# A change to a kernel

A Trainium2 kernel in Tile. Each change is traced through the code before it is run; then its result is given, and at the end why.

## The inputs

From the reference program:

~~~python
kernel_name = 'mk_flamingo_gated_d1_seqx_r4_b375f2'
~~~

The reference program's inputs, by name, type and shape:

~~~text
x: float32 [4, 512, 512]
ctx_1024: float32 [4, 512, 256]
g_xattn: float32 [1]
g_ffn: float32 [1]
L0_xattn_in_proj_w: float32 [512, 256]
L0_xattn_conv_w: float32 [512, 4]
L0_xattn_conv_b: float32 [512]
L0_xattn_x_proj_w: float32 [48, 512]
L0_xattn_dt_proj_w: float32 [512, 16]
L0_xattn_dt_proj_b: float32 [512]
L0_xattn_A_log: float32 [512, 16]
L0_xattn_D: float32 [512]
L0_ffn_W1: float32 [7, 512, 512]
L0_ffn_Wg: float32 [7, 512, 512]
L0_ffn_W2: float32 [7, 512, 512]
L0_ffn_Ws1: float32 [512, 512]
L0_ffn_Wsg: float32 [512, 512]
L0_ffn_Ws2: float32 [512, 512]
L0_ffn_gate_w: float32 [512, 7]
L0_ffn_gate_b: float32 [7]
L0_ffn_biases: float32 [7]
~~~

## The kernel

This version passes the check below. Lines that stand in the diff are not repeated here, as marked.

~~~python
from contextlib import ExitStack
import concourse.bass as bass
import concourse.tile as tile
from concourse import mybir
from concourse.bass import ts
from concourse.masks import make_identity
from concourse._compat import with_exitstack
F32 = mybir.dt.float32
AF = mybir.ActivationFunctionType
ALU = mybir.AluOpType
AX = mybir.AxisListType
PSUM = bass.MemoryType.PSUM
DRAM = bass.MemoryType.DRAM
P = 128
NS = 16
DR = 16
DCONV = 4
NE = 7
TOPK = 3
EPS = 1e-5
NG = 2
I32 = mybir.dt.int32
CW, CB, DTB, DD, AL = 0, 4, 5, 6, 7
NPAR = 7 + NS
@with_exitstack
def gated_ssm_moe(
    ctx: ExitStack,
    tc: tile.TileContext,
    x: bass.AP,
    ctxT: bass.AP,
    g: bass.AP,
    in_wT: bass.AP,
    par: bass.AP,
    x_wT: bass.AP,
    dt_wT: bass.AP,
    w1: bass.AP,
    wg: bass.AP,
    w2: bass.AP,
    ws1: bass.AP,
    wsg: bass.AP,
    ws2: bass.AP,
    gate_w: bass.AP,
    gate_bb: bass.AP,
    out: bass.AP,
):
    nc = tc.nc
    B, L, D = x.shape
    NC = D // P
    NK = ctxT.shape[1] // P
    NX = DR + 2 * NS
    NFULL = L * TOPK // P + 1
    NSLOT = (L * TOPK + NE * (P - 1)) // P
    const = ctx.enter_context(tc.tile_pool(name="const", bufs=1))
    one = ctx.enter_context(tc.tile_pool(name="one", bufs=1))
    two = ctx.enter_context(tc.tile_pool(name="two", bufs=2))
    store = ctx.enter_context(tc.tile_pool(name="store", bufs=1, space=DRAM))
    wpool = ctx.enter_context(tc.tile_pool(name="weights", bufs=2))
    small = ctx.enter_context(tc.tile_pool(name="small", bufs=2))
    dram = ctx.enter_context(tc.tile_pool(name="dram", bufs=2, space=DRAM))
    ps_h = ctx.enter_context(tc.tile_pool(name="ps_h", bufs=1, space=PSUM))
    ps_o = ctx.enter_context(tc.tile_pool(name="ps_o", bufs=1, space=PSUM))
# ... lines 62 to 69 stand in the diff
    nc.sync.dma_start(x_w, x_wT.rearrange("(c p) k -> p c k", p=P))
    dt_w = const.tile([DR, D], F32, tag="dt_w", name="dt_w")
# ... lines 72 to 83 stand in the diff
        nc.gpsimd.memset(tie[:, e, 0:e], 1.0)
    before = const.tile([P, P], F32, tag="before", name="before")
    nc.gpsimd.memset(before, 1.0)
    nc.gpsimd.affine_select(
        before, before, pattern=[[1, P]], compare_op=ALU.is_gt, fill=0.0, base=0, channel_multiplier=-1
    )
    every = const.tile([P, P], F32, tag="every", name="every")
    nc.gpsimd.memset(every, 1.0)
    full_at = const.tile([P, NC], F32, tag="full_at", name="full_at")
    nc.gpsimd.iota(full_at, pattern=[[P, NC]], base=0, channel_multiplier=0,
                   allow_small_or_imprecise_dtypes=True)
    slot_no = const.tile([P, NSLOT], F32, tag="slot_no", name="slot_no")
    nc.gpsimd.iota(slot_no, pattern=[[1, NSLOT]], base=0, channel_multiplier=0,
                   allow_small_or_imprecise_dtypes=True)
# ... lines 98 to 271 stand in the diff
        bj = bp.unsqueeze(2).to_broadcast(full)
        be = bp.unsqueeze(3).to_broadcast(full)
        nc.vector.tensor_tensor(gt, bj, be, ALU.is_gt)
        nc.vector.tensor_tensor(eq, bj, be, ALU.is_equal)
        nc.vector.tensor_tensor(eq, eq, tie.unsqueeze(1).to_broadcast(full), ALU.mult)
# ... lines 277 to 296 stand in the diff
        nc.vector.tensor_tensor(
            filled,
            off[:, NC, :].unsqueeze(2).to_broadcast([P, NE, NC]),
            full_at.unsqueeze(1).to_broadcast([P, NE, NC]),
            ALU.is_gt,
        )
        tiles = tile_("tiles", [NE])
        nc.vector.tensor_reduce(tiles, filled, AX.X, ALU.add)
        upto = tile_("upto", [NE])
        nc.vector.tensor_tensor_scan(upto, every[:, 0:NE], tiles, 0.0, ALU.mult, ALU.add)
        nc.vector.tensor_tensor(tiles, upto, tiles, ALU.subtract)
        pos = tile_("pos", [NC, NE])
        nc.vector.tensor_tensor(pos, pc[:, 0], off[:, 0:NC, :], ALU.add)
# ... lines 310 to 333 stand in the diff
            slot_no.unsqueeze(2).to_broadcast([P, NSLOT, NE]),
            upto.unsqueeze(1).to_broadcast([P, NSLOT, NE]),
            ALU.is_ge,
        )
        expert = tile_("expert", [NSLOT])
        nc.vector.tensor_reduce(expert, past, AX.X, ALU.add)
# ... lines 340 to 473 stand in the diff
    import concourse.tile as _tile
    from concourse import mybir as _mybir
    from concourse.bass_utils import run_bass_kernel_spmd as _run
    a = {k: _np.asarray(v) for k, v in inputs.items()}
    pre = "L0_xattn_"
    nch = a[pre + "D"].shape[0]
    col = lambda v: v.reshape(nch, -1)
    par = _np.concatenate(
        [col(a[pre + k]) for k in ("conv_w", "conv_b", "dt_proj_b", "D", "A_log")], axis=1
    )
    par = par.reshape(nch // P, P, NPAR).transpose(1, 0, 2)
    f = "L0_ffn_"
    ins = [
        ("x", a["x"]),
        ("ctxT", a["ctx_1024"].transpose(0, 2, 1)),
        ("g", _np.stack([a["g_xattn"], a["g_ffn"]], axis=1)),
        ("in_wT", a[pre + "in_proj_w"].T),
        ("par", par),
        ("x_wT", a[pre + "x_proj_w"].T),
        ("dt_wT", a[pre + "dt_proj_w"].T),
        ("w1", a[f + "W1"]), ("wg", a[f + "Wg"]), ("w2", a[f + "W2"]),
        ("ws1", a[f + "Ws1"]), ("wsg", a[f + "Wsg"]), ("ws2", a[f + "Ws2"]),
        ("gate_w", a[f + "gate_w"]),
        ("gate_bb", _np.concatenate([a[f + "gate_b"], a[f + "biases"]])[None, :]),
    ]
    nc = _bacc.Bacc("TRN2", target_bir_lowering=False, num_devices=1)
    arrays, args = {}, []
    for name, v in ins:
        v = _np.ascontiguousarray(v)
        arrays[f"in_{name}_dram"] = v
        args.append(
            nc.dram_tensor(f"in_{name}_dram", v.shape, _mybir.dt.from_np(v.dtype), kind="ExternalInput").ap()
        )
    args.append(nc.dram_tensor("out_0_dram", a["x"].shape, _mybir.dt.float32, kind="ExternalOutput").ap())
    with _tile.TileContext(nc) as tc:
        gated_ssm_moe(tc, *args)
    r = _run(nc, [arrays], core_ids=[0])
    return r.results[0]["out_0_dram"]
~~~

## The check

Each version is built for the chip and then run in the instruction-level simulator with its race detector on. The run must end, and the outputs must be finite and agree with the reference within bounds. A version can fail by a data race, a semaphore race, a deadlock, NaN or inf, wrong values, a read of memory that it has not written, or a refusal by the build. The simulator fills memory that was never written with NaN and refuses most reads of bytes that still belong to an earlier tile. Tile gives a tile its slot at its first write; tiles of one tag take their slots in the order in which the code first writes them, while other ready work may be reordered; a deadlock over slots is found when the kernel is built.

## Change 1, to the kernel above

~~~diff
--- before.py
+++ after.py
@@ -62,8 +62,18 @@
     ps_t = ctx.enter_context(tc.tile_pool(name="ps_t", bufs=2, space=PSUM))
     ps_s = ctx.enter_context(tc.tile_pool(name="ps_s", bufs=1, space=PSUM))
     ps_a = ctx.enter_context(tc.tile_pool(name="ps_a", bufs=2, space=PSUM))
+    ctx.enter_context(tc.manual_schedule())
     in_w = const.tile([P, NK, D], F32, tag="in_w", name="in_w")
     nc.sync.dma_start(in_w, in_wT.rearrange("(k p) e -> p k e", p=P))
+    def load_ctx(b):
+        cT = one.tile([P, NK, L], F32, tag="cT", name=f"cT_{b}")
+        nc.sync.dma_start(cT, ctxT[b].rearrange("(k p) l -> p k l", p=P))
+        return cT
+    def load_x(b):
+        xx = two.tile([P, NC, D], F32, tag="xx", name=f"xx_{b}")
+        nc.sync.dma_start(xx, x[b].rearrange("(c p) d -> p c d", p=P))
+        return xx
+    ctxs, xxs = {0: load_ctx(0)}, {}
     pr = const.tile([P, NC, NPAR], F32, tag="pr", name="pr")
     nc.sync.dma_start(pr, par)
     x_w = const.tile([P, NC, NX], F32, tag="x_w", name="x_w")
@@ -72,12 +82,18 @@
     nc.sync.dma_start(dt_w, dt_wT)
     gs = const.tile([P, 2], F32, tag="gs", name="gs")
     nc.sync.dma_start(gs, g.to_broadcast([P, 2]))
+    xxs[0] = load_x(0)
     gw = const.tile([P, NC, NE], F32, tag="gw", name="gw")
-    gbb = const.tile([P, 2, NE], F32, tag="gbb", name="gbb")
+    nc.sync.dma_start(gw, gate_w.rearrange("(c p) e -> p c e", p=P))
+    gb = const.tile([NE, 1], F32, tag="gb", name="gb")
+    nc.sync.dma_start(gb, gate_bb[:, 0:NE].rearrange("o e -> e o"))
+    bias = const.tile([P, NE], F32, tag="bias", name="bias")
+    nc.sync.dma_start(bias, gate_bb[:, NE : 2 * NE].to_broadcast([P, NE]))
+    between = const.tile([P, 1], F32, tag="between", name="between")
+    mhalf = const.tile([P, NC], F32, tag="mhalf", name="mhalf")
+    nc.gpsimd.memset(mhalf, -0.5)
     ident = const.tile([P, P], F32, tag="ident", name="ident")
     make_identity(nc, ident)
-    mhalf = const.tile([P, NC], F32, tag="mhalf", name="mhalf")
-    nc.gpsimd.memset(mhalf, -0.5)
     tie = const.tile([P, NE, NE], F32, tag="tie", name="tie")
     nc.gpsimd.memset(tie, 0.0)
     for e in range(1, NE):
@@ -98,174 +114,192 @@
     choice = const.tile([P, TOPK], F32, tag="choice", name="choice")
     nc.gpsimd.iota(choice, pattern=[[1, TOPK]], base=0, channel_multiplier=0,
                    allow_small_or_imprecise_dtypes=True)
-    xs = store.tile([NSLOT * P, D], F32, tag="xs", name="xs")
+    xs = [store.tile([NSLOT * P, D], F32, tag=f"xs{k}", name=f"xs{k}") for k in range(2)]
     ys = store.tile([NSLOT * P, D], F32, tag="ys", name="ys")
     empty = two.tile([P, D], F32, tag="xn", bufs=NC, name="empty")
     nc.gpsimd.memset(empty, 0.0)
-    nc.scalar.dma_start(
-        xs.rearrange("(i p) d -> p i d", p=P), empty.unsqueeze(1).to_broadcast([P, NSLOT, D])
-    )
-    nc.scalar.dma_start(
-        ys[NFULL * P :, :].rearrange("(i p) d -> p i d", p=P),
-        empty.unsqueeze(1).to_broadcast([P, NSLOT - NFULL, D]),
-    )
+    def clear():
+        for dst, n in ((xs[0], 0), (ys, NFULL), (xs[1], 0)):
+            nc.sync.dma_start(
+                dst[n * P :, :].rearrange("(i p) d -> p i d", p=P),
+                empty.unsqueeze(1).to_broadcast([P, NSLOT - n, D]),
+            )
     tg = const.tile([P, 2], F32, tag="tg", name="tg")
     nc.scalar.activation(tg, gs, AF.Tanh)
     a_neg = const.tile([P, NC, NS], F32, tag="a_neg", name="a_neg")
     nc.scalar.activation(a_neg, pr[:, :, AL : AL + NS], AF.Exp)
-    nc.vector.tensor_scalar(a_neg, a_neg, -1.0, None, ALU.mult)
-    def norm_stats(xx, what):
-        st = small.tile([P, NC, 6], F32, tag="st", name=f"st_{what}")
-        mv = small.tile([P, NC, 2], F32, tag=f"mv{what[0]}", name=f"mv_{what}")
-        for c in range(NC):
-            nc.vector.bn_stats(st[:, c, :], xx[:, c, :])
-            nc.vector.bn_aggr(mv[:, c, :], st[:, c, :])
+    def stats(st, mv, xx, c):
+        nc.vector.bn_stats(st[:, c, :], xx[:, c, :])
+        nc.vector.bn_aggr(mv[:, c, :], st[:, c, :])
+    def row_scale(mv, what):
         ve = small.tile([P, NC], F32, tag="ve", name=f"ve_{what}")
         nc.vector.tensor_scalar(ve, mv[:, :, 1], EPS, None, ALU.add)
         rstd = small.tile([P, NC], F32, tag=f"rstd{what[0]}", name=f"rstd_{what}")
         nc.gpsimd.tensor_tensor(rstd, ve, mhalf, ALU.pow)
-        return mv, rstd
-    def load(b):
-        cT = one.tile([P, NK, L], F32, tag="cT", name=f"cT_{b}")
-        nc.sync.dma_start(cT, ctxT[b].rearrange("(k p) l -> p k l", p=P))
-        xx = two.tile([P, NC, D], F32, tag="xx", name=f"xx_{b}")
-        nc.sync.dma_start(xx, x[b].rearrange("(c p) d -> p c d", p=P))
-        return cT, xx
-    def ssm(b, cT, xx, done):
-        mv, rstd = norm_stats(xx, f"z_{b}")
-        nmr = small.tile([P, NC], F32, tag="nmr", name=f"nmr_{b}")
+        nmr = small.tile([P, NC], F32, tag=f"nmr{what[0]}", name=f"nmr_{what}")
         nc.vector.scalar_tensor_tensor(nmr, mv[:, :, 0], -1.0, rstd, ALU.mult, ALU.mult)
+        return rstd, nmr
+    state = {}
+    def pre(b):
+        cT = ctxs.pop(b)
         u = one.tile([P, NC, L], F32, tag="u", name=f"u_{b}")
+        xcs = []
+        def silu(c):
+            nc.scalar.activation(u[:, c, :], xcs[c], AF.Silu)
         for c in range(NC):
-            pin = ps_s.tile([P, L], F32, tag="s", name=f"pin_{b}_{c}")
+            pin = spare(f"pin_{b}_{c}")
             for k in range(NK):
                 nc.tensor.matmul(pin, in_w[:, k, ts(c, P)], cT[:, k, :], start=(k == 0), stop=(k == NK - 1))
-            xp = two.tile([P, L + DCONV - 1], F32, tag="xp", name=f"xp_{b}_{c}")
-            nc.gpsimd.memset(xp[:, 0 : DCONV - 1], 0.0)
-            nc.scalar.copy(xp[:, DCONV - 1 :], pin)
             xc = two.tile([P, L], F32, tag="t", bufs=3, name=f"xc_{b}_{c}")
+            xcs.append(xc)
             last = CW + DCONV - 1
-            nc.vector.tensor_scalar(
-                xc, xp[:, DCONV - 1 :], pr[:, c, last : last + 1], pr[:, c, CB : CB + 1], ALU.mult, ALU.add
+            nc.scalar.activation(
+                xc, pin, AF.Identity, bias=pr[:, c, CB : CB + 1], scale=pr[:, c, last : last + 1]
             )
-            for k in range(DCONV - 1):
+            for k in range(1, DCONV):
                 nc.vector.scalar_tensor_tensor(
-                    xc, xp[:, k : k + L], pr[:, c, CW + k : CW + k + 1], xc, ALU.mult, ALU.add
+                    xc[:, k:], pin[:, 0 : L - k], pr[:, c, last - k : last - k + 1], xc[:, k:],
+                    ALU.mult, ALU.add,
                 )
-            nc.scalar.activation(u[:, c, :], xc, AF.Silu)
-            yield
-        pxd = ps_s.tile([P, L], F32, tag="s", name=f"pxd_{b}")
+            if c > 0:
+                silu(c - 1)
+            yield 2.3
+        silu(NC - 1)
+        pxd = spare(f"pxd_{b}")
         for c in range(NC):
             nc.tensor.matmul(pxd[:NX, :], x_w[:, c, :], u[:, c, :], start=(c == 0), stop=(c == NC - 1))
         xd = one.tile([NX, L], F32, tag="xd", name=f"xd_{b}")
         nc.scalar.copy(xd, pxd[:NX, :])
         rows = dram.tile([2, NS, L], F32, tag="rows", name=f"rows_{b}")
         nc.sync.dma_start(rows.rearrange("k n l -> (k n) l"), xd[DR:NX, :])
+        bcs = {0: load_bc(b, rows, 0), NG: load_bc(b, rows, NG)}
+        yield 2.0
         delta = one.tile([P, NC, L], F32, tag="delta", name=f"delta_{b}")
         y = one.tile([P, NC, L], F32, tag="y", name=f"y_{b}")
         z = [two.tile([P, NG, L], F32, tag="h", name=f"z_{b}_{i}") for i in range(NC // NG)]
         for c in range(NC):
-            pdt = ps_s.tile([P, L], F32, tag="s", name=f"pdt_{b}_{c}")
+            pdt = spare(f"pdt_{b}_{c}")
             nc.tensor.matmul(pdt, dt_w[:, ts(c, P)], xd[0:DR, :], start=True, stop=True)
-            nc.vector.tensor_scalar(delta[:, c, :], pdt, pr[:, c, DTB : DTB + 1], None, ALU.add)
-            zc = z[c // NG][:, c % NG, :]
-            nc.vector.scalar_tensor_tensor(zc, delta[:, c, :], -1.0, delta[:, c, :], ALU.mult, ALU.min)
-            nc.scalar.activation(zc, zc, AF.Exp)
-        yield
+            dtb = pr[:, c, DTB : DTB + 1]
+            nc.scalar.activation(z[c // NG][:, c % NG, :], pdt, AF.Abs, bias=dtb)
+            nc.scalar.activation(delta[:, c, :], pdt, AF.Relu, bias=dtb)
+            yield 1.0
+        for i in range(NC // NG):
+            nc.scalar.activation(z[i], z[i], AF.Exp, scale=-1.0)
+        yield 1.5
         for i in range(NC // NG):
             nc.scalar.activation(y[:, i * NG : (i + 1) * NG, :], z[i], AF.Ln, bias=1.0)
+        yield 1.0
         for c in range(NC):
             zc = z[c // NG][:, c % NG, :]
             wm = two.tile([P, L], F32, tag="t", bufs=3, name=f"wm_{b}_{c}")
-            nc.vector.tensor_scalar(wm, zc, 1.0, -1.0, ALU.add, ALU.add)
-            nc.vector.tensor_tensor(wm, zc, wm, ALU.subtract)
-            nc.vector.tensor_tensor(wm, wm, y[:, c, :], ALU.add)
-            nc.vector.scalar_tensor_tensor(delta[:, c, :], delta[:, c, :], 0.0, wm, ALU.max, ALU.add)
-            nc.vector.tensor_scalar(y[:, c, :], u[:, c, :], pr[:, c, DD : DD + 1], None, ALU.mult)
+            nc.vector.tensor_scalar(wm, zc, 1.0, None, ALU.add)
+            nc.vector.scalar_tensor_tensor(wm, wm, 1.0, zc, ALU.subtract, ALU.subtract)
+            nc.vector.tensor_tensor(wm, y[:, c, :], wm, ALU.subtract)
+            nc.vector.tensor_tensor(delta[:, c, :], delta[:, c, :], wm, ALU.add)
+            nc.scalar.activation(y[:, c, :], u[:, c, :], AF.Copy, scale=pr[:, c, DD : DD + 1])
             nc.vector.tensor_tensor(u[:, c, :], u[:, c, :], delta[:, c, :], ALU.mult)
-            yield
-        before_it = None
-        def in_turn(inst):
-            nonlocal before_it
-            if before_it is not None:
-                tc.add_manual_dep(
-                    inst.ins, before_it.ins.name,
-                    mybir.DependencyInfo(mybir.DependencyClass.NoSync, mybir.DependencyReason.DATA),
-                )
-            before_it = inst
+            yield 3.0
+        state[b] = u, delta, y, rows, bcs
+    def load_bc(b, rows, g0):
+        bc = two.tile([P, 2, NG, L], F32, tag="bc", name=f"bc_{b}_{g0}")
+        nc.sync.dma_start(bc, rows[:, g0 : g0 + NG, :].partition_broadcast(P))
+        return bc
+    def loop(b):
+        u, delta, y, rows, bcs = state[b]
+        szs, gates = [], []
         for g0 in range(0, NS, NG):
-            bc = two.tile([P, 2, NG, L], F32, tag="bc", name=f"bc_{b}_{g0}")
-            nc.sync.dma_start(bc, rows[:, g0 : g0 + NG, :].partition_broadcast(P))
+            bc = bcs.pop(g0)
             for c in range(NC):
                 who = f"{b}_{g0}_{c}"
                 h = two.tile([P, NG, L], F32, tag="h", name=f"h_{who}")
                 nc.gpsimd.tensor_tensor(
                     h, bc[:, 0], u[:, c, :].unsqueeze(1).to_broadcast([P, NG, L]), ALU.mult
                 )
+                if g0 + NG == NS and c > 0:
+                    gates.append((y[:, c - 1, :], szs[c - 1]))
+                    nc.gpsimd.tensor_tensor(y[:, c - 1, :], y[:, c - 1, :], szs[c - 1], ALU.mult)
                 for j in range(NG):
                     da = ps_a.tile([P, L], F32, tag="da", name=f"da_{who}_{j}")
                     nc.scalar.activation(
                         da, delta[:, c, :], AF.Exp, scale=a_neg[:, c, g0 + j : g0 + j + 1]
                     )
-                    in_turn(nc.vector.tensor_tensor_scan(h[:, j, :], da, h[:, j, :], 0.0, ALU.mult, ALU.add))
-                in_turn(nc.vector.tensor_tensor(h, h, bc[:, 1], ALU.mult))
+                    nc.vector.tensor_tensor_scan(h[:, j, :], da, h[:, j, :], 0.0, ALU.mult, ALU.add)
+                nc.vector.tensor_tensor(h, h, bc[:, 1], ALU.mult)
                 for j in range(NG):
-                    in_turn(nc.vector.tensor_tensor(y[:, c, :], y[:, c, :], h[:, j, :], ALU.add))
-                yield
-        for c in range(NC):
-            sz = two.tile([P, L], F32, tag="t", bufs=3, name=f"sz_{b}_{c}")
-            nc.scalar.activation(
-                sz, xx[:, c, :], AF.Silu, bias=nmr[:, c : c + 1], scale=rstd[:, c : c + 1]
-            )
-            nc.gpsimd.tensor_tensor(y[:, c, :], y[:, c, :], sz, ALU.mult)
-        yield
+                    nc.vector.tensor_tensor(y[:, c, :], y[:, c, :], h[:, j, :], ALU.add)
+                yield 5.0
+                if g0 == 8 and c == 0 and b + 1 < B:
+                    ctxs[b + 1] = load_ctx(b + 1)
+                if g0 == 10:
+                    if c == 0:
+                        st = small.tile([P, NC, 6], F32, tag="st", name=f"st_z_{b}")
+                        mv = small.tile([P, NC, 2], F32, tag="mvz", name=f"mv_z_{b}")
+                    stats(st, mv, xxs[b], c)
+                    if c == NC - 1:
+                        rstd, nmr = row_scale(mv, f"z_{b}")
+                if g0 == 12 and c == NC - 1:
+                    for k in range(NC):
+                        sz = two.tile([P, L], F32, tag="xn", bufs=NC, name=f"sz_{b}_{k}")
+                        szs.append(sz)
+                        nc.scalar.activation(
+                            sz, xxs[b][:, k, :], AF.Silu, bias=nmr[:, k : k + 1], scale=rstd[:, k : k + 1]
+                        )
+            if g0 + 2 * NG < NS:
+                bcs[g0 + 2 * NG] = load_bc(b, rows, g0 + 2 * NG)
+        nc.gpsimd.tensor_tensor(y[:, NC - 1, :], y[:, NC - 1, :], szs[NC - 1], ALU.mult)
+        state[b] = y
+    def post(b):
+        y, xx = state.pop(b), xxs[b]
+        st = small.tile([P, NC, 6], F32, tag="st", name=f"st_f_{b}")
+        mv = small.tile([P, NC, 2], F32, tag="mvf", name=f"mv_f_{b}")
         for t in range(NC):
-            pt = ps_s.tile([P, D], F32, tag="s", name=f"pt_{b}_{t}")
+            pt = spare(f"pt_{b}_{t}")
             for c in range(NC):
                 nc.tensor.transpose(pt[:, ts(c, P)], y[:, c, ts(t, P)], ident)
             nc.vector.scalar_tensor_tensor(xx[:, t, :], pt, tg[:, 0:1], xx[:, t, :], ALU.mult, ALU.add)
-        yield
-        mv2, rstd2 = norm_stats(xx, f"f_{b}")
+            stats(st, mv, xx, t)
+            yield 2.0
+        rstd, nmr = row_scale(mv, f"f_{b}")
         xnT = one.tile([P, NC, L], F32, tag="xnT", name=f"xnT_{b}")
         xns = []
         for t in range(NC):
             xn = two.tile([P, D], F32, tag="xn", bufs=NC, name=f"xn_{b}_{t}")
             xns.append(xn)
-            nc.vector.tensor_scalar(
-                xn, xx[:, t, :], mv2[:, t, 0:1], rstd2[:, t : t + 1], ALU.subtract, ALU.mult
+            nc.scalar.activation(
+                xn, xx[:, t, :], AF.Identity, bias=nmr[:, t : t + 1], scale=rstd[:, t : t + 1]
             )
-            pn = ps_s.tile([P, NC, P], F32, tag="s", name=f"pn_{b}_{t}")
+            pn = spare(f"pn_{b}_{t}").rearrange("p (c q) -> p c q", c=NC)
             for c in range(NC):
                 nc.tensor.transpose(pn[:, c, :], xn[:, ts(c, P)], ident)
             nc.scalar.copy(xnT[:, :, ts(t, P)], pn)
-            yield
-        done.append((xx, xnT, xns))
-    STEPS = 3 * NC + 1 + NC * NS // NG + 2
-    def route(b, xnT):
-        pg = ps_s.tile([P, NC, NE], F32, tag="s", name=f"pg_{b}")
+            yield 2.0
+        pl = spare(f"pl_{b}")
+        for c in range(NC):
+            nc.tensor.matmul(pl[:NE, :], gw[:, c, :], xnT[:, c, :], start=(c == 0), stop=(c == NC - 1))
+        lg = two.tile([P, L], F32, tag="t", bufs=3, name=f"lg_{b}")
+        nc.scalar.activation(lg[:NE, :], pl[:NE, :], AF.Identity, bias=gb)
+        yield 4.0
+        pg = spare(f"pg_{b}")[:, 0 : NC * NE].rearrange("p (t e) -> p t e", t=NC)
         for t in range(NC):
-            for c in range(NC):
-                nc.tensor.matmul(
-                    pg[:, t, :], xnT[:, c, ts(t, P)], gw[:, c, :], start=(c == 0), stop=(c == NC - 1)
-                )
+            nc.tensor.transpose(pg[:, t, :], lg[:NE, ts(t, P)], ident[:NE, :NE])
         def tile_(name, shape):
             return small.tile([P, *shape], F32, tag=name, name=f"{name}_{b}")
         def over_t(ap):
             return ap.unsqueeze(1).to_broadcast([P, NC, NE])
         def over_e(ap):
             return ap.unsqueeze(2).to_broadcast([P, NC, NE])
+        s = tile_("s", [NC])
+        nc.vector.tensor_reduce(s, pg, AX.X, ALU.max)
         pb = tile_("pb", [NC, NE])
-        nc.vector.tensor_tensor(pb, pg, over_t(gbb[:, 0, :]), ALU.add)
-        s = tile_("s", [NC])
-        nc.vector.tensor_reduce(s, pb, AX.X, ALU.max)
-        nc.vector.tensor_tensor(pb, pb, over_e(s), ALU.subtract)
+        nc.vector.tensor_tensor(pb, pg, over_e(s), ALU.subtract)
         nc.scalar.activation(pb, pb, AF.Exp)
         s2 = tile_("s2", [NC])
         nc.vector.tensor_reduce(s2, pb, AX.X, ALU.add)
         nc.vector.reciprocal(s2, s2)
         nc.vector.tensor_tensor(pb, pb, over_e(s2), ALU.mult)
         bp = tile_("bp", [NC, NE])
-        nc.vector.tensor_tensor(bp, pb, over_t(gbb[:, 1, :]), ALU.add)
+        nc.vector.tensor_tensor(bp, pb, over_t(bias), ALU.add)
         gt = tile_("gt", [NC, NE, NE])
         eq = tile_("eq", [NC, NE, NE])
         full = [P, NC, NE, NE]
@@ -277,20 +311,34 @@
         nc.vector.tensor_tensor(gt, gt, eq, ALU.add)
         rank = tile_("rank", [NC, NE])
         nc.vector.tensor_reduce(rank, gt, AX.X, ALU.add)
+        sel = tile_("sel", [NC, NE])
+        nc.vector.tensor_scalar(sel, rank, TOPK - 0.5, None, ALU.is_lt)
+        pc = spare(f"pc_{b}")[:, 0 : 2 * NC * NE].rearrange("p (k t e) -> p k t e", k=2, t=NC)
+        nc.tensor.matmul(pc[:, 0], before, sel, start=True, stop=True)
+        nc.tensor.matmul(pc[:, 1], every, sel, start=True, stop=True)
         we = tile_("we", [NC, NE])
-        nc.vector.scalar_tensor_tensor(we, rank, TOPK - 0.5, pb, ALU.is_lt, ALU.mult)
+        nc.vector.tensor_tensor(we, sel, pb, ALU.mult)
         s3 = tile_("s3", [NC])
         nc.vector.tensor_reduce(s3, we, AX.X, ALU.add)
         nc.vector.reciprocal(s3, s3)
         nc.vector.tensor_scalar(s3, s3, tg[:, 1:2], None, ALU.mult)
         nc.vector.tensor_tensor(we, we, over_e(s3), ALU.mult)
-        sel = tile_("sel", [NC, NE])
-        nc.vector.tensor_scalar(sel, rank, TOPK - 0.5, None, ALU.is_lt)
-        pc = ps_s.tile([P, 2, NC, NE], F32, tag="s", name=f"pc_{b}")
-        nc.tensor.matmul(pc[:, 0], before, sel, start=True, stop=True)
-        nc.tensor.matmul(pc[:, 1], every, sel, start=True, stop=True)
+        chosen = [P, NC, TOPK, NE]
+        eqk = tile_("eqk", [NC, TOPK, NE])
+        for t in range(NC):
+            nc.vector.tensor_tensor(
+                eqk[:, t],
+                rank[:, t, :].unsqueeze(1).to_broadcast([P, TOPK, NE]),
+                choice.unsqueeze(2).to_broadcast([P, TOPK, NE]),
+                ALU.is_equal,
+            )
+        pk = tile_("pk", [NC, TOPK, NE])
+        nc.vector.tensor_tensor(pk, eqk, we.unsqueeze(2).to_broadcast(chosen), ALU.mult)
+        wk = tile_("wk", [NC, TOPK])
+        nc.vector.tensor_reduce(wk, pk, AX.X, ALU.add)
         off = tile_("off", [NC + 1, NE])
         nc.vector.memset(off[:, 0, :], 0.0)
+        yield 7.0
         for t in range(NC):
             nc.vector.tensor_tensor(off[:, t + 1, :], off[:, t, :], pc[:, 1, t, :], ALU.add)
         filled = tile_("filled", [NE, NC])
@@ -310,24 +358,20 @@
         nc.vector.scalar_tensor_tensor(
             pos, tiles.unsqueeze(1).to_broadcast([P, NC, NE]), float(P), pos, ALU.mult, ALU.add
         )
-        chosen = [P, NC, TOPK, NE]
-        eqk = tile_("eqk", [NC, TOPK, NE])
-        for t in range(NC):
-            nc.vector.tensor_tensor(
-                eqk[:, t],
-                rank[:, t, :].unsqueeze(1).to_broadcast([P, TOPK, NE]),
-                choice.unsqueeze(2).to_broadcast([P, TOPK, NE]),
-                ALU.is_equal,
-            )
         pk = tile_("pk", [NC, TOPK, NE])
         nc.vector.tensor_tensor(pk, eqk, pos.unsqueeze(2).to_broadcast(chosen), ALU.mult)
         posk = tile_("posk", [NC, TOPK])
         nc.vector.tensor_reduce(posk, pk, AX.X, ALU.add)
         place = small.tile([P, NC, TOPK], I32, tag="place", name=f"place_{b}")
         nc.vector.tensor_copy(place, posk)
-        nc.vector.tensor_tensor(pk, eqk, we.unsqueeze(2).to_broadcast(chosen), ALU.mult)
-        wk = tile_("wk", [NC, TOPK])
-        nc.vector.tensor_reduce(wk, pk, AX.X, ALU.add)
+        for t in range(NC):
+            for k in range(TOPK):
+                put = nc.gpsimd.indirect_dma_start(
+                    xs[b % 2], bass.IndirectOffsetOnAxis(ap=place[:, t, k : k + 1], axis=0), xns[t], None
+                )
+                tc.declare_no_dep(put.ins, group=f"put_{b}", reason="places are all different")
+                tc.add_to_no_dep_group(f"put_{b}", put.ins)
+                nc.gpsimd.memset(between, 0.0)
         past = tile_("past", [NSLOT, NE])
         nc.vector.tensor_tensor(
             past,
@@ -340,134 +384,261 @@
         table = small.tile([P, NSLOT + 1], I32, tag="table", name=f"table_{b}")
         nc.vector.tensor_scalar(table[:, 0:NSLOT], expert, NE - 1.0, None, ALU.min)
         nc.vector.tensor_copy(table[:, NSLOT : NSLOT + 1], upto[:, NE - 1 : NE])
-        return place, wk, table
-    def gather_tokens(b, xns, place):
-        for t in range(NC):
-            for k in range(TOPK):
-                nc.gpsimd.indirect_dma_start(
-                    xs, bass.IndirectOffsetOnAxis(ap=place[:, t, k : k + 1], axis=0), xns[t], None
-                )
-    def load_expert(what, s1, sg, s2):
-        got = []
-        for tag, src in (("w1", s1), ("wg", sg), ("w2", s2)):
-            t = wpool.tile([P, NC, D], F32, tag=tag, name=f"{tag}_{what}")
-            nc.sync.dma_start(t, src)
-            got.append(t)
-        return got
-    def shared(b, xnT, xx, tick):
-        t1, tgw, t2 = load_expert(f"s{b}", *(w.rearrange("(c p) h -> p c h", p=P) for w in (ws1, wsg, ws2)))
-        hT = one.tile([P, NC, L], F32, tag="hTs", name=f"hTs_{b}")
-        for hc in range(NC):
-            p1 = ps_h.tile([P, L], F32, tag="p1", name=f"p1s_{b}_{hc}")
-            for c in range(NC):
-                nc.tensor.matmul(p1, t1[:, c, ts(hc, P)], xnT[:, c, :], start=(c == 0), stop=(c == NC - 1))
-            p2 = ps_h.tile([P, L], F32, tag="p2", name=f"p2s_{b}_{hc}")
-            for c in range(NC):
-                nc.tensor.matmul(p2, tgw[:, c, ts(hc, P)], xnT[:, c, :], start=(c == 0), stop=(c == NC - 1))
-            sg = two.tile([P, L], F32, tag="sg", name=f"sgs_{b}_{hc}")
-            nc.scalar.activation(sg, p1, AF.Silu)
-            nc.vector.tensor_tensor(hT[:, hc, :], sg, p2, ALU.mult)
-            tick()
-        for t in range(NC):
-            po = ps_o.tile([P, D], F32, tag="po", name=f"pos_{b}_{t}")
-            for hc in range(NC):
-                nc.tensor.matmul(po, hT[:, hc, ts(t, P)], t2[:, hc, :], start=(hc == 0), stop=(hc == NC - 1))
-            nc.vector.scalar_tensor_tensor(xx[:, t, :], po, tg[:, 1:2], xx[:, t, :], ALU.mult, ALU.add)
-    def turned(src, what):
-        pt = ps_t.tile([P, NC, P], F32, tag="pt", name=f"pt_{what}")
-        for c in range(NC):
-            nc.tensor.transpose(pt[:, c, :], src[:, ts(c, P)], ident)
-        t = two.tile([P, NC, P], F32, tag="turned", bufs=4, name=f"turned_{what}")
-        nc.scalar.copy(t, pt)
-        return t
-    def tile_in(b, i, table):
-        what = f"{b}_{i}"
+        yield 4.0
+        ready[b] = xnT, place, wk, table
+    ready = {}
+    front = True
+    n_spare = 0
+    def spare(name):
+        nonlocal n_spare
+        n_spare += 1
+        if front:
+            pool, tag = ((ps_s, "s"), (ps_h, "p1"), (ps_t, "pt"), (ps_h, "p2"), (ps_t, "pt"), (ps_o, "po"))[n_spare % 6]
+            return pool.tile([P, L], F32, tag=tag, name=name)
+        return ps_s.tile([P, L], F32, tag="s", name=name)
+    class Weights:
+        def __init__(self, what, src):
+            self.what, self.src, self.t = what, src, {}
+        def load(self, k):
+            t = wpool.tile([P, NC, D], F32, tag=f"w{k}", name=f"w{k}_{self.what}")
+            nc.sync.dma_start(t, self.src(k))
+            self.t[k] = t
+    def shared_weights(b):
+        return Weights(f"s{b}", lambda k: (ws1, wsg, ws2)[k].rearrange("(c p) h -> p c h", p=P))
+    def tile_weights(b, i, table):
         e = nc.values_load(
             table[0:1, i : i + 1], engines=[mybir.EngineType.SP], min_val=0, max_val=NE - 1,
             skip_runtime_bounds_check_because="a count of comparisons, cut off at NE - 1",
         )
-        xt = two.tile([P, D], F32, tag="xt", name=f"xt_{what}")
-        nc.sync.dma_start(xt, xs[ts(i, P), :])
-        t1, tgw, t2 = load_expert(
-            what, *(w[bass.ds(e, 1)].rearrange("o (c p) h -> p (o c) h", p=P) for w in (w1, wg, w2))
+        return Weights(
+            f"{b}_{i}", lambda k: (w1, wg, w2)[k][bass.ds(e, 1)].rearrange("o (c p) h -> p (o c) h", p=P)
         )
-        xT = turned(xt, f"x_{what}")
-        p1 = ps_h.tile([P, D], F32, tag="p1", name=f"p1_{what}")
+    def turn(src, what):
+        pt = ps_t.tile([P, NC, P], F32, tag="pt", name=f"pt_{what}")
         for c in range(NC):
-            nc.tensor.matmul(p1, xT[:, c, :], t1[:, c, :], start=(c == 0), stop=(c == NC - 1))
-        p2 = ps_h.tile([P, D], F32, tag="p2", name=f"p2_{what}")
+            nc.tensor.transpose(pt[:, c, :], src[:, ts(c, P)], ident)
+        return pt
+    def turned(pt, what):
+        t = two.tile([P, NC, P], F32, tag="turned", bufs=3, name=f"turned_{what}")
+        nc.scalar.copy(t, pt)
+        return t
+    def mm(pool, tag, name, lhs, rhs):
+        p = pool.tile([P, D], F32, tag=tag, name=name)
         for c in range(NC):
-            nc.tensor.matmul(p2, xT[:, c, :], tgw[:, c, :], start=(c == 0), stop=(c == NC - 1))
-        h = two.tile([P, D], F32, tag="sg", name=f"sg_{what}")
-        nc.scalar.activation(h, p1, AF.Silu)
-        nc.vector.tensor_tensor(h, h, p2, ALU.mult)
-        return b, i, h, t2
-    def tile_out(b, i, h, t2):
-        what = f"{b}_{i}"
-        hT = turned(h, f"h_{what}")
-        po = ps_o.tile([P, D], F32, tag="po", name=f"po_{what}")
-        for c in range(NC):
-            nc.tensor.matmul(po, hT[:, c, :], t2[:, c, :], start=(c == 0), stop=(c == NC - 1))
-        yo = two.tile([P, D], F32, tag="yo", name=f"yo_{what}")
-        nc.scalar.copy(yo, po)
-        nc.sync.dma_start(ys[ts(i, P), :], yo)
+            nc.tensor.matmul(p, lhs(c), rhs(c), start=(c == 0), stop=(c == NC - 1))
+        return p
+    def rows_in(b, i):
+        xt = two.tile([P, D], F32, tag="xt", name=f"xt_{b}_{i}")
+        nc.sync.dma_start(xt, xs[b % 2][ts(i, P), :])
+        return xt
     def rest(b, i, table, n):
         with tc.If(n > i):
-            tile_out(*tile_in(b, i, table))
+            what = f"{b}_{i}"
+            w = tile_weights(b, i, table)
+            for k in range(3):
+                w.load(k)
+            xT = turned(turn(rows_in(b, i), f"x_{what}"), f"x_{what}")
+            p1 = mm(ps_h, "p1", f"p1_{what}", lambda c: xT[:, c, :], lambda c: w.t[0][:, c, :])
+            p2 = mm(ps_h, "p2", f"p2_{what}", lambda c: xT[:, c, :], lambda c: w.t[1][:, c, :])
+            h = two.tile([P, D], F32, tag="sg", name=f"h_{what}")
+            nc.scalar.activation(h, p1, AF.Silu)
+            nc.vector.tensor_tensor(h, h, p2, ALU.mult)
+            hT = turned(turn(h, f"h_{what}"), f"h_{what}")
+            po = mm(ps_o, "po", f"po_{what}", lambda c: hT[:, c, :], lambda c: w.t[2][:, c, :])
+            yo = two.tile([P, D], F32, tag="yo", name=f"yo_{what}")
+            nc.scalar.copy(yo, po)
+            nc.sync.dma_start(ys[ts(i, P), :], yo)
             if i + 1 < NSLOT:
                 rest(b, i + 1, table, n)
     def combine(b, xx, place, wk):
+        def add(t, k, got):
+            nc.vector.scalar_tensor_tensor(
+                xx[:, t, :], got, wk[:, t, k : k + 1], xx[:, t, :], ALU.mult, ALU.add
+            )
+            if k == TOPK - 1:
+                nc.sync.dma_start(out[b, ts(t, P), :], xx[:, t, :])
+        behind = []
         for t in range(NC):
             for k in range(TOPK):
                 got = two.tile([P, D], F32, tag="got", bufs=3, name=f"got_{b}_{t}_{k}")
                 nc.gpsimd.indirect_dma_start(
                     got, None, ys, bass.IndirectOffsetOnAxis(ap=place[:, t, k : k + 1], axis=0)
                 )
-                nc.vector.scalar_tensor_tensor(
-                    xx[:, t, :], got, wk[:, t, k : k + 1], xx[:, t, :], ALU.mult, ALU.add
-                )
-            nc.sync.dma_start(out[b, ts(t, P), :], xx[:, t, :])
-    TICKS = NC + NFULL - 1
-    cT, xx = load(0)
-    nc.sync.dma_start(gw, gate_w.rearrange("(c p) e -> p c e", p=P))
-    nc.sync.dma_start(gbb.rearrange("p k e -> p (k e)"), gate_bb.to_broadcast([P, 2 * NE]))
-    done = []
-    for _ in ssm(0, cT, xx, done):
-        pass
-    left = None
-    for b in range(B):
-        xx, xnT, xns = done.pop()
-        place, wk, table = route(b, xnT)
-        gather_tokens(b, xns, place)
-        if left is not None:
-            combine(*left)
-        following, ticks, taken = iter(()), 0, 0
-        if b + 1 < B:
-            following = ssm(b + 1, *load(b + 1), done)
-        def tick():
-            nonlocal ticks, taken
-            ticks += 1
-            while taken * TICKS < ticks * STEPS:
-                taken += 1
-                next(following, None)
-        shared(b, xnT, xx, tick)
-        pending = None
-        for i in range(NFULL):
-            got = tile_in(b, i, table)
-            if pending is not None:
-                tile_out(*pending)
-            pending = got
-            tick()
-        tile_out(*pending)
-        for _ in following:
-            pass
+                behind.append((t, k, got))
+                if len(behind) == 3:
+                    add(*behind.pop(0))
+                    yield
+        for a in behind:
+            add(*a)
+        yield
+    SLOT = 3.5
+    def experts(b, left):
+        xnT, place, wk, table = ready.pop(b)
+        xx = xxs[b]
+        ws = held.pop(b)
         n = nc.values_load(
             table[0:1, NSLOT : NSLOT + 1], min_val=0, max_val=NSLOT,
             skip_runtime_bounds_check_because="no more tiles than NSLOT can be in use",
         )
+        W = {-1: ws, 0: tile_weights(b, 0, table)}
+        for k in range(3):
+            W[0].load(k)
+        hTs = one.tile([P, NC, L], F32, tag="hTs", name=f"hTs_{b}")
+        xt, xT, hs, hT = {}, {}, {}, {}
+        prev = left if left is not None else iter(())
+        def others():
+            return 0.75 if next(prev, 0) is None else 0.0
+        def sgs(hc, p1):
+            sg = two.tile([P, L], F32, tag="sg", name=f"sgs_{b}_{hc}")
+            nc.scalar.activation(sg, p1, AF.Silu)
+            return sg
+        p2, sg = None, None
+        for hc in range(NC):
+            p1 = mm(ps_h, "p1", f"p1s_{b}_{hc}", lambda c: ws.t[0][:, c, ts(hc, P)], lambda c: xnT[:, c, :])
+            if p2 is not None:
+                nc.vector.tensor_tensor(hTs[:, hc - 1, :], sg, p2, ALU.mult)
+            yield SLOT, 0.7 + others()
+            sg = sgs(hc, p1)
+            p2 = mm(ps_h, "p2", f"p2s_{b}_{hc}", lambda c: ws.t[1][:, c, ts(hc, P)], lambda c: xnT[:, c, :])
+            yield SLOT, others()
+        W[1] = tile_weights(b, 1, table)
+        W[1].load(0)
+        W[1].load(1)
+        xt[0], xt[1] = rows_in(b, 0), rows_in(b, 1)
+        nc.vector.tensor_tensor(hTs[:, NC - 1, :], sg, p2, ALU.mult)
+        def second(t):
+            pos = mm(ps_o, "po", f"pos_{b}_{t}", lambda c: hTs[:, c, ts(t, P)], lambda c: ws.t[2][:, c, :])
+            if t == NC - 1:
+                W[1].load(2)
+            return pos
+        def sum_up(t, pos):
+            nc.vector.scalar_tensor_tensor(xx[:, t, :], pos, tg[:, 1:2], xx[:, t, :], ALU.mult, ALU.add)
+        pos = {}
+        pt = turn(xt[0], f"x_{b}_0")
+        ptx, pth, po = {}, {}, {}
+        xT[0] = turned(pt, f"x_{b}_0")
+        last_tile = NFULL - 1
+        for i in range(NFULL + 1):
+            real = i <= last_tile
+            if real:
+                what = f"{b}_{i}"
+                p1 = mm(ps_h, "p1", f"p1_{what}", lambda c: xT[i][:, c, :], lambda c: W[i].t[0][:, c, :])
+            if i - 2 in po:
+                yo = two.tile([P, D], F32, tag="yo", name=f"yo_{b}_{i - 2}")
+                nc.scalar.copy(yo, po.pop(i - 2))
+                nc.sync.dma_start(ys[ts(i - 2, P), :], yo)
+            if real and 2 <= i + 1 <= last_tile:
+                W[i + 1].load(2)
+            if i in (0, 1):
+                yield SLOT, others()
+                if i == 1:
+                    sum_up(1, pos[1])
+                pos[2 * i] = second(2 * i)
+            if real:
+                yield SLOT, others()
+            if real:
+                h = two.tile([P, D], F32, tag="sg", name=f"h_{what}")
+                nc.scalar.activation(h, p1, AF.Silu)
+                hs[i] = h
+                if i + 2 <= last_tile:
+                    W[i + 2] = tile_weights(b, i + 2, table)
+                    W[i + 2].load(0)
+            if i - 1 in hs:
+                pth[i - 1] = turn(hs.pop(i - 1), f"h_{b}_{i - 1}")
+            if i in (0, 1):
+                sum_up(2 * i, pos[2 * i])
+            if real:
+                p2 = mm(ps_h, "p2", f"p2_{what}", lambda c: xT[i][:, c, :], lambda c: W[i].t[1][:, c, :])
+                yield SLOT + 0.6, 0.2 + others()
+            if i - 1 in pth:
+                hT[i - 1] = turned(pth.pop(i - 1), f"h_{b}_{i - 1}")
+            if real:
+                nc.vector.tensor_tensor(hs[i], hs[i], p2, ALU.mult)
+                if i + 2 <= last_tile:
+                    W[i + 2].load(1)
+            if i + 1 <= last_tile:
+                pt = turn(xt.pop(i + 1), f"x_{b}_{i + 1}")
+                xT[i + 1] = turned(pt, f"x_{b}_{i + 1}")
+                if i + 2 <= last_tile:
+                    xt[i + 2] = rows_in(b, i + 2)
+            if i == 0:
+                pos[1] = second(1)
+            if i == 1:
+                pos[3] = second(3)
+                yield SLOT, others()
+                sum_up(3, pos[3])
+            if i - 1 in hT:
+                po[i - 1] = mm(
+                    ps_o, "po", f"po_{b}_{i - 1}", lambda c: hT[i - 1][:, c, :], lambda c: W[i - 1].t[2][:, c, :]
+                )
+            yield SLOT + 0.6, 0.7 + others()
+            if i == last_tile and b + 1 < B:
+                held[b + 1] = shared_weights(b + 1)
+                for k in range(2):
+                    held[b + 1].load(k)
+        i = last_tile
+        yo = two.tile([P, D], F32, tag="yo", name=f"yo_{b}_{i}")
+        nc.scalar.copy(yo, po.pop(i))
+        nc.sync.dma_start(ys[ts(i, P), :], yo)
+        if b + 1 < B:
+            held[b + 1].load(2)
+        for _ in prev:
+            pass
         rest(b, NFULL, table, n)
-        left = b, xx, place, wk
-    combine(*left)
+        if b + 2 < B:
+            xxs[b + 2] = load_x(b + 2)
+        lefts[b] = combine(b, xx, place, wk)
+    held, lefts = {}, {}
+    def ssm_line():
+        nonlocal clear
+        yield from pre(0)
+        clear()
+        held[0] = shared_weights(0)
+        for k in range(3):
+            held[0].load(k)
+        xxs[1] = load_x(1)
+        for b in range(B):
+            yield from loop(b)
+            a, z = post(b), pre(b + 1) if b + 1 < B else iter(())
+            while True:
+                d = next(a, None)
+                if d is None:
+                    break
+                yield d
+                d = next(z, None)
+                if d is not None:
+                    yield d
+            yield None
+            for d in z:
+                yield d
+    line = ssm_line()
+    tV = tP = 0.0
+    def advance_ssm():
+        nonlocal tV
+        d = next(line, 0)
+        if d:
+            tV += d
+        return d
+    while advance_ssm() is not None:
+        pass
+    left = None
+    for b in range(B):
+        front = False
+        tP = max(tP, tV)
+        for pe, dve in experts(b, left):
+            tP += pe
+            tV += dve
+            while tV < tP:
+                d = advance_ssm()
+                if d is None:
+                    break
+                if d == 0:
+                    break
+        while b + 1 < B and b + 1 not in ready:
+            advance_ssm()
+        left = lefts.pop(b)
+    for _ in left:
+        pass
 def kernel(**inputs):
     import numpy as _np
     import concourse.bacc as _bacc
~~~

### Trace

1. The hunks, in the diff's order.
 - Setup: `tc.manual_schedule()`; `load_ctx`/`load_x`, with `cT` (1 slot) and `xx` (2 slots).
 - Constants: `gb` [7,1] and `bias` [128,7] replace `gbb`; `gw` is loaded here; `between`; `mhalf` moves up.
 - Stores: two `xs` tensors; `clear()` runs later, on SP.
 - `pre`/`loop`/`post`: the convolution reads PSUM directly; softplus is rebuilt with Abs and Relu; PSUM tiles come from `spare`; `sz` moves to tag `xn`.
 - Routing: logits are computed transposed in `pl`; `pc` lives across a yield; scatters form a no-dependency group.
 - Experts: weight tags `w0..w2` (2 slots each), `turned` 3, `po` 1, and a generator that interleaves everything.

2. Sizes. `pos[2 * i]`, `second(1)` and `second(3)` fit NC=4, so D=512, and the transposes give L=512. NFULL = 1536/128+1 = 13 and NSLOT = (1536+889)//128 = 18. PSUM holds s 1, p1 1, p2 1, po 1, pt 2 and da 2, so exactly 8 banks, each tile at most 2 KiB.

3. Names. `gw`, `gb` and `bias` each have a DMA before use. `par` and `dt_w` still load. `gbb` and `in_turn` have no remaining reader. `clear`, `front` and `n_spare` are enclosing variables set before the generator runs. `pk` is allocated twice, and the first is consumed by `wk` before the second.

4. Operand rules. The tap `scalar_tensor_tensor(xc[:, k:], pin[:, 0 : L - k], ..., xc[:, k:])` has one PSUM tensor input, within VectorE's limit as the Trainium skill gives it on the PSUM page. GpSimd's multiplications use `h`, `bc`, `u`, `y` and `sz`, all SBUF. `pl[:NE,:]` contracts 128 partitions into 7 rows; `ident[:NE, :NE]` turns 7×128 into 128×7. The four transposes into one bank accumulate nothing.

5. Arithmetic. Tap k multiplies the input shifted by k with weight `last - k`, and shortening the range replaces the zero padding. Softplus: `delta` = relu(v), z = exp(-|v|), y = ln(1+z), `wm` = ((1+z)-1)-z, so y-wm restores the rounding loss, and adding relu(v) is right. Skipping `gb` before softmax would matter, but `lg` adds it with `bias=gb`. `bias` then enters only `bp`, as `gbb[:, 1]` did.

6. Is the single `s` slot ever wanted while its tile is live? The pt, pn and pl tiles are all consumed before their yields. `pg` is consumed before `pc` is written. `pc` is not: `yield 7.0` precedes `pc[:, 1, t, :]`. Counting `post` yields: four pt, four pn, one logits, so this is the tenth. The tenth step of `pre` comes after four pin, one pxd and four pdt steps: it is `nc.scalar.activation(z[i], z[i], AF.Exp, scale=-1.0)`, which takes no spare tile. Step eleven is Ln, also without one. In the front phase the six-way rotation leaves still more distance.

7. Tag `t` (3 slots): xc_0 is released by `silu(0)` in trip 1, before xc_3. `lg` is read one post step later, with at most one other allocation between. Tag `xn` (4 slots): `empty` is read by `clear()` before `sz` takes the slots; `sz` of batch b is multiplied out before `post(b)` writes its `xn` tiles, and those are scattered before the next `sz`. `y_{b+1}` is first written at pre step 11, after the transposes of `y_b` in post steps 1 to 4.

8. `bc` (2 slots): groups 0 and 2 load in `pre`; group g0+4 loads after the four steps of g0, so its slot's readers come earlier. `gates` multiplies `y[:, c - 1, :]` only after the final additions for that c.

9. Scatter: `declare_no_dep` is limited to group `put_{b}`. Places are distinct by rank and offset, so members write different rows. The group says nothing about `rows_in`, whose ordinary dependency on `xs` covers its reads. With two `xs`, batch b+1 does not scatter into the tensor that batch b reads. `clear()` is traced before any scatter and fills both.

10. PSUM `po`: second(0), sum_up(0), second(1), sum_up(1), second(2), sum_up(2), second(3), sum_up(3), then po_0. Each reader precedes the next writer. po_0 is copied at i=2 before po_1 is written, and po_12 after the loop.

11. Tags `w0` and `w1`: W[1] follows the shared products; W[2] loads 0 and 1 after tile 0's p1 and p2. These close. Tag `w2` differs. At i=1 `W[i + 1].load(2)` loads W[2] while ws and W[0] hold both slots; second(3) releases ws only later in the text, and it is second(3) that loads W[1]. At i=5, W[6] likewise wants the slot of W[4], read by po_4 at the end of that trip.

12. Is that a cycle? SP waits for second(3) on TensorE. TensorE up to there needs W[1] parts 0 and 1 and xt[2], all issued on SP earlier. VectorE's sum_up(1) and sum_up(2) sit behind a few SSM steps, whose `bc` was loaded at least four steps back. W[1].load(2) then waits for po_0, which needs only W[0]. At i=5, TensorE needs xt[6], issued during i=4. No dependency returns to SP, provided engines keep separate order. Whether the builder under manual order insists on textual release first is not shown.

13. `xx`: `load_x(b + 2)` is written before `combine(b)` finishes with xx_b, both on SP at the end. For B of 3 or more, that would close a cycle: the load waits for out DMAs queued behind it. For B = 2, the guard `if b + 2 < B` never holds. The bare `xxs[1] = load_x(1)` shows that B is at least 2.

14. `combine(b-1)` gathers all of `ys` within ten yields, whereas `ys` is rewritten first at i=2, after about fifteen. `got` has three slots and at most three pending. `place`, `wk` and `table` have two slots, and combine ends before the second-next routing.

15. Weighing: values, PSUM slots and ordering close. The riskiest new access is the early `W[i + 1].load(2)`, closed by TensorE needing nothing issued on SP behind it. The remaining danger is a slot deadlock, from that load under strict textual order or from `load_x(b + 2)` if B exceeds 2. The forecast is a pass, with deadlock as the chief alternative.

Verdict before the run: it passes the check (chance of passing: 64 in 100).

### Result

The version deadlocked.

~~~text
DeadlockException: Deadlock detected!
Tile w0_0_13_2080 (needed by I-2076, BassTileConditionalBlock from kernel.py::435) is waiting for a slot of tag 'w0' of pool 'weights' (bufs=2); only 1 of that tag's slots is held (by w0_s1_2035), but this control-flow block can't start until as many are free as its body uses.
If the tiles on a line above must be live at the same time, raise bufs= for their tag or give some of them another tag.
  line 679, in kernel: with _tile.TileContext(nc) as tc:
~~~

## Trying a fix

The message says the conditional block holding `w0_0_13` cannot start: tag `w0` has 2 slots, its body uses as many as are free without `w0_s1`, and `w0_s1` holds 1. `rest(b, NFULL, table, n)` with NFULL 13 writes `w0` to `w2` for tiles 13 to 17. Before it, at `i == last_tile`, change 1 loads `held[b + 1]`, batch 1's shared weights, whose readers come only in `experts(1)`, behind the block. The block waits for the slot and the readers wait for the block. The shared loads can follow `rest`. The same slip stands in `load_x(b + 2)`: written before `combine(b)` has read `xx_b`, it would block for B above 2, so it belongs at the end of `combine`.

~~~diff
--- before.py
+++ after.py
@@ -471,4 +471,6 @@
         for a in behind:
             add(*a)
+        if b + 2 < B:
+            xxs[b + 2] = load_x(b + 2)
         yield
     SLOT = 3.5
@@ -573,19 +575,15 @@
                 )
             yield SLOT + 0.6, 0.7 + others()
-            if i == last_tile and b + 1 < B:
-                held[b + 1] = shared_weights(b + 1)
-                for k in range(2):
-                    held[b + 1].load(k)
         i = last_tile
         yo = two.tile([P, D], F32, tag="yo", name=f"yo_{b}_{i}")
         nc.scalar.copy(yo, po.pop(i))
         nc.sync.dma_start(ys[ts(i, P), :], yo)
-        if b + 1 < B:
-            held[b + 1].load(2)
         for _ in prev:
             pass
         rest(b, NFULL, table, n)
-        if b + 2 < B:
-            xxs[b + 2] = load_x(b + 2)
+        if b + 1 < B:
+            held[b + 1] = shared_weights(b + 1)
+            for k in range(3):
+                held[b + 1].load(k)
         lefts[b] = combine(b, xx, place, wk)
     held, lefts = {}, {}
~~~

At `rest` every weight tile already written has all its readers in front of the block, so both slots of `w0`, `w1` and `w2` come free. The shared loads still precede `experts(b + 1)`. For B above 2, `load_x` now follows the last reads of `xx_b` and comes some eight SSM steps into `loop(b + 2)`, well before group 10 asks for it. No slot or byte is added. A race or another slot cycle in later batches may have been hidden; a pass is likelier. Chance of passing: 80 in 100.

The patched version produced NaN or inf.

~~~text
NonfiniteError: h_0_2_3_339 has 86 nonfinite elements, 0.06561279296875%
~~~

### A second try, on top of the first

The build now ends, so the slot deadlock is gone and a numerical fault that it hid shows: `h_0_2_3` has 86 nonfinite elements of 128 x 2 x 512. That tile is batch 0, `g0` 2, `c` 3. Change 1 dropped `nc.vector.tensor_scalar(a_neg, a_neg, -1.0, None, ALU.mult)`, so `a_neg` stays exp(A_log), above 0. `delta` is a softplus, not negative, hence `da` = exp(`a_neg` * `delta`) is at least 1 where it must be at most 1, and the scan over 512 positions grows until it overflows. No other line supplies the sign: negating `delta` would also flip `u * delta`. The repair puts the negation back after its Exp. The other signs, in `nmr` and in `scale=-1.0` for `z`, are present.

~~~diff
--- before.py
+++ after.py
@@ -129,4 +129,5 @@
     a_neg = const.tile([P, NC, NS], F32, tag="a_neg", name="a_neg")
     nc.scalar.activation(a_neg, pr[:, :, AL : AL + NS], AF.Exp)
+    nc.vector.tensor_scalar(a_neg, a_neg, -1.0, None, ALU.mult)
     def stats(st, mv, xx, c):
         nc.vector.bn_stats(st[:, c, :], xx[:, c, :])
~~~

With the sign back every `da` lies between 0 and 1, so the scan decays and `h` stays finite for every group and chunk. The line writes `a_neg` in place before any step of `ssm_line` and takes no new space, and Tile orders its readers after it. The run stopped early in batch 0, so the routing, the scatters and the expert phase have not yet been exercised; a race or wrong value there is the remaining risk. A pass is likelier. Chance of passing: 83 in 100.

The patched version passed the check.

The pass confirms that both faults are gone, though the patched version was not run on a chip. Keeping the shared loads behind `rest` cures the deadlock, but gives up their prefetch across the `If`. The `load_x` hunk was not tested alone, and "some eight SSM steps" into `loop(b + 2)` is an estimate that is too high: by the costs in the printed yields it is about three. The first cause's "as many as are free without `w0_s1`" misreads the message: that leaves one slot, and the body needs both.

## Why change 1 failed

The deciding rule comes from the message: as it puts it, a control-flow block can't start until as many slots are free as its body uses, so under `tc.manual_schedule()`, where the block and the readers written behind it keep their order, a tile that is held across it, leaves fewer slots of its tag than the body uses, and has its readers behind it closes a cycle. Before the change, `shared` loaded the next batch's weights only after `rest`. For the second fault, a decaying scan needs a negative exponent, which the deleted in-place negation supplied.

On a chip. The build stops while the instructions are being ordered, so no program exists and nothing reaches a chip.

The trace in hindsight. Step 11 stopped at the loop's own `w2` loads and never carried `held[b + 1].load(k)` to `rest`, so its "These close" for `w0` and `w1` is false. Step 12's "No dependency returns to SP" concerns the loop's `w2` loads, which the patched version keeps; it does not cover the `If`, which starts as one unit. Listing the weight tiles still unread at `rest(b, NFULL, table, n)` would have shown the conflict.

Step 5 is incomplete: it checks softplus and the taps but not the sign of `a_neg`, whose deleted negation step 1 does not list either, and the run after the first try gave nonfinite values. Step 15's "values, PSUM slots and ordering close" is false for the same two reasons, the values and the ordering.

Step 13's suspicion about `load_x(b + 2)` was sound for more than two batches (not tested alone); the patched version moves that load into `combine`, after the last `add`.

To carry over. When a prefetch is moved ahead of a Tile `If`, list the tiles still unread at the block's start and compare the slots left of each tag with those that the block's body uses, nested levels included. When a diff removes an in-place sign change, check that some printed line still supplies the sign.
